# A change to a kernel

A Trainium2 kernel in raw Bass. Each change is traced through the code before it is run; then its result is given, and at the end why.

## The inputs

The reference program's inputs, by name, type and shape:

~~~text
x: float32 [3125, 256]
src: int32 [53125]
dst: int32 [53125]
L0_gnn_W1: float32 [256, 256]
L0_gnn_b1: float32 [256]
L0_gnn_W2: float32 [256, 256]
L0_gnn_b2: float32 [256]
L0_ffn_Wr: float32 [256, 8]
L0_ffn_br: float32 [8]
L0_ffn_ln_g: float32 [8, 256]
L0_ffn_ln_b: float32 [8, 256]
L0_ffn_W1: float32 [8, 256, 1024]
L0_ffn_b1: float32 [8, 1024]
L0_ffn_W2: float32 [8, 1024, 256]
L0_ffn_b2: float32 [8, 256]
L1_gnn_W: float32 [8, 256, 32]
L1_gnn_a: float32 [8, 160]
L1_ffn_gate_w: float32 [256, 16]
L1_ffn_gate_b: float32 [16]
L1_ffn_w1: float32 [16, 256, 512]
L1_ffn_b1: float32 [16, 512]
L1_ffn_w2: float32 [16, 512, 256]
L1_ffn_b2: float32 [16, 256]
L1_ffn_gamma: float32 [256]
L1_ffn_beta: float32 [256]
~~~

## The kernel

This version passes the check below. Parts that the changes do not touch are left out, as marked.

~~~python
import concourse.bass as bass
from concourse import mybir
from contextlib import ExitStack
F32 = mybir.dt.float32
BF16 = mybir.dt.bfloat16
FP16 = mybir.dt.float16
I32 = mybir.dt.int32
ALU = mybir.AluOpType
ACT = mybir.ActivationFunctionType
AX = mybir.AxisListType.X
P = 128
N, D, E = 3125, 256, 53125
# ... lines 13 to 91 left out
def idle_products(nc, c, bank, count):
    for _ in range(count):
        nc.tensor.matmul(bank[:, 0:4 * P].rearrange("p (r e) -> p r e", e=P), c["ones_b"][:, :], c["before_b"][:, :].unsqueeze(1).to_broadcast([P, 4, P]),
                         start=True, stop=True)
# ... lines 96 to 219 left out
        earlier = m.sb("earlier", [P, DEPTH, PIECE * P], FP16)
# ... lines 221 to 400 left out
                nc.tensor.matmul(ps_x[:, BINS:2 * BINS], c["before"][:, :], total[:, :], start=True, stop=True)
# ... lines 402 to 422 left out
                nc.vector.tensor_scalar(later_h[:, :], c["before"][:, :], -1.0, None, ALU.add).then_inc(named, 1)
# ... lines 424 to 563 left out
        nothing = m.sb("nothing", [P, QP], FP16)
# ... lines 565 to 729 left out
    return nc.values_load_multi_w_load_instructions(e["tiles"][0:1, bass.ds(first, count)], engines=[engine], min_val=0, max_val=NT - 1,
                                                    skip_runtime_bounds_check_because="tiles are held under NT when the table is made")[1]
def aggregate(nc, c, e, table, slot_d, acc, bring, lent):
    banks = HALF // 2
    BEFORE = PAIRS
    turns = Q // SLOTS
    with Names(nc, "sum0") as m:
        g = Gather(m, D, rows=[lent[0][:, s, :] if s < LENT else lent[1][:, s - LENT, :] for s in range(SLOTS)])
        pick = [lent[1][:, SLOTS - LENT + h * HALF * P // D:SLOTS - LENT + (h + 1) * HALF * P // D, :].rearrange("p r d -> p (r d)").rearrange("p (s q) -> p s q", q=P)
                for h in range(2)]
        ps = [m.ps(f"ps{i}") for i in range(banks)]
        apart, pick_ready, summed, added, tick = (m.sem(n) for n in ("apart", "pick_ready", "summed", "added", "tick"))
        slot_rows = m.sb("slot_rows", [P, -(-QP // P), P], FP16)
        passed = m.sb("passed", [P, QP + 1])
        ones_q = m.sb("ones_q", [P, QP])
        over = m.sb("over", [P, QP])
        count = m.sb("count", [P, QP], FP16)
        end_hot = m.sb("end_hot", [P, ENDS, P], FP16)
        end_chunk = m.sb("end_chunk", [P, ENDS, QP], FP16)
        within_ps, ends_ps = m.ps("within_ps"), m.ps("ends_ps")
        end_ready, end_placed, ends_kept = (m.sem(n) for n in ("end_ready", "end_placed", "ends_kept"))
        cleared = m.sem("cleared")
        ends_done, slots_ready, slots_turned, rows_kept, rows_out = (m.sem(n) for n in ("ends_done", "slots_ready", "slots_turned", "rows_kept", "rows_out"))
        groups = [(g, min(P, QP - g * P)) for g in range(-(-QP // P))]
        with nc.Block() as block:
            @block.sync
            def _(sp):
                sp.wait_ge(rows_kept, 1)
                for g, n in groups:
                    sp.dma_start(slot_d[g * P:g * P + n, :], slot_rows[0:n, g, :]).then_inc(rows_out, 16)
                sp.wait_ge(rows_out, 16 * len(groups))
                for n, part in enumerate(bring):
                    sp.wait_ge(summed, BEFORE + PAIRS * (n + 1))
                    part(sp)
            @block.gpsimd
            def _(pool):
                for k in range(Q):
                    if k >= SLOTS and k % 2 == 0:
                        pool.wait_ge(summed, BEFORE + (k - SLOTS) // 2 + 1)
                    pool.indirect_dma_start(out=g.rows[k % SLOTS], out_offset=None, in_=table[:, :],
                                            in_offset=bass.IndirectOffsetOnAxis(ap=e["slot_dst"][:, k:k + 1], axis=0)).then_inc(g.landed[k % SLOTS // 2], 16)
            @block.scalar
            def _(act):
                nc.scalar.activation(acc[:, :], c["ones"][:, 0:1].to_broadcast([P, NT * D]), ACT.Copy, scale=0.0).then_inc(cleared, 1)
                act.wait_ge(slots_ready, 1)
                with act.Fori(0, turns) as i:
                    for h in range(2):
                        act.wait_ge(summed, PAIRS * i + HALF // 2 * (h + 1))
                        act.sem_inc(tick, 1)
                        for s in range(HALF):
                            last = nc.scalar.activation(pick[h][:, s, :], c["count_f"][:, 0:P], ACT.Abs, scale=-1.0,
                                                        bias=e["slot_src"][:, bass.ds((2 * i + h) * HALF + s, 1)])
                        last.then_inc(apart, 1)
                        act.wait_ge(apart, 2 * i + h + 1)
                        act.sem_inc(tick, 1)
                        nc.scalar.activation(pick[h], pick[h], ACT.Relu, scale=-1.0, bias=c["ones"][:, 0:1]).then_inc(pick_ready, 1)
            @block.tensor
            def _(pe):
                pe.sem_inc(summed, BEFORE)
                for t in range(NT):
                    pe.wait_ge(end_ready, t + 1)
                    pe.sem_inc(tick, 1)
                    nc.tensor.matmul(within_ps[:, 0:QP], end_hot[:, t % ENDS, :], end_chunk[:, t % ENDS, :], start=(t == 0), stop=(t == NT - 1)).then_inc(end_placed, 1)
                pe.wait_ge(ends_kept, 1)
                nc.tensor.matmul(ends_ps[:, 0:QP], c["ones"][:, :], e["slot_src"][:, :], start=True, stop=True).then_inc(ends_done, 1)
                nc.tensor.matmul(within_ps[:, 0:QP], c["upto"][:, :], e["slot_src"][:, :], start=True, stop=True).then_inc(ends_done, 1)
                pe.wait_ge(slots_ready, 1)
                for group, n in groups:
                    last = nc.tensor.transpose(ends_ps[0:n, group * P:(group + 1) * P], e["slot_src"][:, group * P:group * P + n], c["ident"][:, :])
                last.then_inc(slots_turned, 1)
                with pe.Fori(0, turns) as i:
                    for s in range(SLOTS):
                        k, h = SLOTS * i + s, s // HALF
                        if s % HALF == 0:
                            pe.wait_ge(pick_ready, 2 * i + h + 1)
                        pair = (SLOTS // 2) * i + s // 2
                        if s % 2 == 0:
                            pe.wait_ge(g.landed[s // 2], 32 * i + 32)
                            pe.wait_ge(added, pair + 1)
                            pe.sem_inc(tick, 1)
# ... lines 810 to 815 stand in the diff
                    for j, tile in enumerate(pair):
                        ve.drain()
                        if j == 0:
                            ve.wait_ge(summed, BEFORE + k // 2 + 1)
                        mine = acc[:, bass.ds(tile * D, D)]
                        last = nc.vector.tensor_tensor(mine, mine, ps[s // 2 % banks][:, j * D:(j + 1) * D], ALU.add)
                    last.then_inc(added, 1)
                ve.sem_inc(added, banks)
                nc.vector.memset(ones_q[:, :], 1.0)
                nc.vector.memset(passed[:, 0:1], 0.0)
                ve.drain()
                nc.vector.tensor_tensor_scan(passed[:, 1:QP + 1], ones_q[:, :], ones_q[:, :], 0.0, ALU.mult, ALU.add)
                ve.drain()
                nc.vector.tensor_copy(count[:, :], passed[:, 0:QP])
                ve.drain()
                for t in range(NT):
                    s = t % ENDS
                    if t >= ENDS:
                        ve.wait_ge(end_placed, t - ENDS + 1)
                    nc.vector.tensor_scalar(end_hot[:, s, :], count[:, 0:P], e["end_r"][:, t:t + 1], None, ALU.is_equal)
                    nc.vector.tensor_scalar(end_chunk[:, s, :], count[:, :], e["end_q"][:, t:t + 1], None, ALU.is_equal).then_inc(end_ready, 1)
                ve.wait_ge(end_placed, NT)
                nc.vector.tensor_copy(e["slot_src"][:, :], within_ps[:, 0:QP]).then_inc(ends_kept, 1)
                nc.vector.tensor_scalar(over[:, :], e["slot_node"][:, :], float(NT - 1), float(P), ALU.min, ALU.mult)
                ve.drain()
                ve.wait_ge(ends_done, 2)
                nc.vector.tensor_tensor_scan(passed[:, 1:QP + 1], ones_q[:, :], ends_ps[:, 0:QP], 0.0, ALU.mult, ALU.add)
                nc.vector.tensor_tensor(over[:, :], within_ps[:, 0:QP], over[:, :], ALU.subtract)
                ve.drain()
                nc.vector.tensor_tensor(ones_q[:, :], over[:, :], passed[:, 0:QP], ALU.add)
                ve.drain()
                nc.vector.tensor_scalar(over[:, :], ones_q[:, :], float(P), -float(P + 1), ALU.is_ge, ALU.mult)
                ve.drain()
                nc.vector.tensor_tensor(e["slot_src"][:, :], ones_q[:, :], over[:, :], ALU.add).then_inc(slots_ready, 1)
                ve.drain()
                nc.vector.scalar_tensor_tensor(e["slot_node"][:, :], e["slot_node"][:, :], float(P + 1), e["slot_src"][:, :], ALU.mult, ALU.add)
                nc.vector.tensor_scalar(e["per"][:, :], e["degree"][:, :], 1.0, None, ALU.max)
                ve.drain()
                nc.vector.reciprocal(e["per"][:, :], e["per"][:, :])
                ve.wait_ge(slots_turned, 1)
                for group, n in groups:
                    last = nc.vector.tensor_copy(slot_rows[0:n, group, :], ends_ps[0:n, group * P:(group + 1) * P])
                last.then_inc(rows_kept, 1)
                ve.wait_ge(cleared, 1)
                for i in range(turns):
                    tiles = tiles_of(nc, nc.vector.engine, e, SLOTS * i, SLOTS)
                    for s in range(0, SLOTS, 2):
                        add_pair(SLOTS * i + s, s, tiles[s:s + 2])
                ve.wait_ge(added, banks + Q // 2)
def aggregate_saved(nc, c, e, acc, odd, weight, saved_d):
    banks = HALF // 2
    turns = Q // SLOTS
    FOUR = SLOTS // 4
    MINE = FOUR - 1
    with Names(nc, "sum1") as m:
        rows_in = m.sb("rows", [P, SLOTS, HROW])
        scaled = m.sb("scaled", [P, SLOTS, HROW])
        pick = m.sb("pick", [P, 4, FOUR, P])
        ps = [m.ps(f"ps{i}") for i in range(banks)]
        landed = [m.sem(f"landed{p}") for p in range(PAIRS)]
        apart, pick_ready, chosen, scaled_ready, summed, added, joined, weighed, tick = (
            m.sem(n) for n in ("apart", "pick_ready", "chosen", "scaled_ready", "summed", "added", "joined", "weighed", "tick"))
        count_ps = m.ps("count_ps")
        sums = (acc, odd)
        with nc.Block() as block:
            @block.sync
            def _(sp):
                def load(i, p):
                    h = p // (PAIRS // 2)
                    mine = slice(2 * p % HALF * HROW, (2 * p % HALF + 2) * HROW)
                    sp.dma_start(rows_in[:, 2 * p:2 * p + 2, :].rearrange("p s w -> p (s w)"),
                                 saved_d[bass.ds(2 * i + h, 1), :, mine].rearrange("o p w -> p (o w)")).then_inc(landed[p], 16)
                for p in range(PAIRS):
                    load(0, p)
                with sp.Fori(1, turns) as i:
                    for p in range(PAIRS):
                        sp.wait_ge(scaled_ready, PAIRS * i - PAIRS + p + 1)
                        load(i, p)
            @block.gpsimd
            def _(pool):
# ... lines 896 to 976 left out
def route(nc, layer, c, e, a, x, acc, r, w, gate, gate_bias, z_d, again, bring):
# ... lines 978 to 981 left out
    with Names(nc, f"route{tag}") as m:
# ... lines 983 to 1035 left out
        with nc.Block() as block:
# ... lines 1037 to 1083 left out
            def _(pe):
# ... lines 1085 to 1090 left out
                def multiply(n):
# ... lines 1092 to 1097 left out
                    idle_products(nc, c, total_ps[1], 1 if again else 2)
                idle_products(nc, c, total_ps[1], 8 if again else 28)
# ... lines 1100 to 1288 left out
def experts(nc, layer, c, a, acc, r, w, z_d, ys_d, ending):
# ... lines 1290 to 1294 left out
    with Names(nc, f"experts{tag}") as m:
# ... lines 1296 to 1317 left out
        with nc.Block() as block:
# ... lines 1319 to 1356 left out
            def _(pe):
# ... lines 1358 to 1386 left out
                idle_products(nc, c, out_ps[1], 12)
# ... lines 1388 to 1756 left out
def scores(nc, c, e, split, h_d, saved_d, slot_d, coef, score, node_t, change):
# ... lines 1758 to 1761 left out
    with Names(nc, "scores") as m:
# ... lines 1763 to 1790 left out
        with nc.Block() as block:
# ... lines 1792 to 1818 left out
            def _(pe):
# ... lines 1820 to 1835 left out
                def reduce(i, p, last_turn=False):
# ... lines 1837 to 1846 left out
                    if not last_turn:
                        idle_products(nc, c, idle_ps, 1)
# ... lines 1849 to 2191 left out
~~~

## The check

Each version is built for the chip and then run in the instruction-level simulator with its race detector on. The run must end, and the outputs must be finite and agree with the reference within bounds. A version can fail by a data race, a semaphore race, a deadlock, NaN or inf, wrong values, a read of memory that it has not written, or a refusal by the build. The simulator fills memory that was never written with NaN and refuses most reads of bytes that still belong to an earlier tile. The race detector takes semaphore waits and drains, with what follows from them, as order. Queue order serves between TensorE's matmuls and transposes, except in the row-tile case below; on another engine it does not order a compute instruction's write after an earlier compute instruction's read, whatever the distance. It also counts as data races, when nothing orders them, two engines on one PSUM bank and 32-partition quadrant, reads included; two matmuls from different row tiles of one tiling mode into one bank and quadrant; and two Pool instructions in which different Q7 cores both read or both write the same 16 partitions, the cores being counted from each operand's start partition. A wait on an engine's compute instruction covers its earlier compute instructions. Most reads of SBUF or PSUM bytes last written under another tensor's name are refused, padding included.

## Change 1, to the kernel above

~~~diff
--- before.py
+++ after.py
@@ -810,6 +810,7 @@
                         last = nc.tensor.matmul(ps[s // 2 % banks][:, s % 2 * D:(s % 2 + 1) * D], pick[h][:, s % HALF, :], g.rows[s], start=True, stop=True)
                         if s % 2 == 1:
                             last.then_inc(summed, 1)
+                            idle_products(nc, c, within_ps, 1)
             @block.vector
             def _(ve):
                 def add_pair(k, s, pair):
~~~

### Trace

1. The diff has one hunk, in `aggregate`, in the TensorE `Fori(0, turns)`. After `last.then_inc(summed, 1)`, under `if s % 2 == 1`, it adds `idle_products(nc, c, within_ps, 1)`. It touches PSUM `within_ps[:, 0:512]`, reads `c["ones_b"]` and `c["before_b"]`, and changes no semaphore.

2. Shape and legality. With `P = 128`, the output is `bank[:, 0:512]` seen as [128, 4, 128]. The moving operand is `before_b` broadcast to [128, 4, 128], and the stationary one is `ones_b`. That is 512 fp32 columns, exactly the 2 KiB bank that the Trainium skill sets as one matmul's limit. Is `within_ps` that wide? It is made by `m.ps("within_ps")` with no shape, the same form as `m.ps(f"ps{i}")`. The latter takes `s % 2 * D:(s % 2 + 1) * D` with `D = 256`, columns 0..511, so the default is at least 512 wide. The slice is in bounds.

3. Who reads `within_ps`? VectorE reads it twice: `tensor_copy(e["slot_src"], within_ps[:, 0:QP])`, which increments `ends_kept`, and `tensor_tensor(over, within_ps[:, 0:QP], over, subtract)`. Can the idle product overwrite the second before it is read? That read precedes `ve.drain()` and, later on the same engine, the write of `slot_src` with `.then_inc(slots_ready, 1)`. TensorE runs `pe.wait_ge(slots_ready, 1)` before the transposes, hence before turn 0. The read is finished by then.

4. Is there a later reader? In the printed add lines VectorE takes `ps[s // 2 % banks]` only. The end of the vector body copies `ends_ps`, not `within_ps`. ScalarE touches `pick`, `acc` and constants. Once `slots_ready` is 1, no other engine uses the bank, so its contents are dead and the bank-by-quadrant collision has no partner. The `ends_ps` copies may run beside the first idle products, but they are in a different PSUM tensor.

5. TensorE against itself. Turn 0, s=1: matmul s=1 into `ps[0]` columns 256..511 increments `summed`, then the idle product goes into `within_ps`. At s=3 the same happens with `ps[1 % banks]`. A middle turn i repeats this, and the last turn ends with one more idle product after the final increment. All the idle writes are full 128-row matmuls on one queue. PSUM writes land in issue order, and queue order is accepted here. `start=True` clears written bits in its own bank only, so the open sums in `ps[...]` are untouched; those matmuls are `start=True, stop=True` anyway.

6. Semaphore counts. Each pair adds one to `summed`, as before. The idle product has no increment, so `wait_ge(summed, BEFORE + k // 2 + 1)`, the Pool waits and the ScalarE waits see the same values. The increment rides on the real second matmul, whose completion also covers the first. The next instruction on TensorE is either the loop's next wait or a matmul. No wait depends on the idle product, so no cycle arises.

7. The final idle product of turn `turns-1` is not waited for inside this block. Can a later owner of the bank collide with it? A following reader on VectorE or ScalarE that needs a TensorE result in that bank waits on that later matmul, and the wait covers the earlier idle one. A first access by an engine writing PSUM directly is not traced here; the later blocks' opening lines are mostly left out. The SBUF operands it reads are constants under `c`, and nothing printed rewrites them.

8. Are `ones_b` and `before_b` written before `aggregate`? Their making falls in omitted lines. The helper takes the same `c` that `route`, `experts` and `scores` pass, and `aggregate` already uses `c["ones"]`, `c["upto"]` and `c["ident"]`. The place of the writes cannot be checked from the print. Even so, the product's value is never read into an output.

9. Pace. Each pair gains one 512-column product, and no wait counts time. Pool reuse of `g.rows` waits on `summed`, and the idle product reads neither `g.rows` nor `pick`, so it lengthens no buffer's life.

10. Weighing. The riskiest new access is the first idle write over `within_ps` after VectorE's subtract has read it. `pe.wait_ge(slots_ready, 1)`, with the increment placed after that read and a drain, closes it. What remains is the unseen creation of the bf16 constants and the unseen next access to the bank. Neither shows a failure in the printed lines, so the forecast is that the version passes.

Verdict before the run: it passes the check (chance of passing: 88 in 100).

### Result

The version passed the check. It also gave the right result on a Trainium2 chip.

## Why change 1 passed

A near version failed with a data race:

~~~text
PsumBankConflict: PSUM bank conflict (core 0): PE WRITE(sum0_ends_ps) and the earlier DVE READ(sum0_ends_ps) both use PSUM bank 6, partitions 0-31, and nothing orders them: the earlier instruction is DVE instruction #956 and engine PE is only synchronized with DVE instructions through #949.
Prior Instruction I-5306 : DVE TensorCopy out=[dt.float16@sum0_slot_rows_set+384:[[512, 64], [1, 128]]] in=[dt.float32@sum0_ends_ps_set+384:[[512, 64], [1, 128]]]  update:S[sum0_rows_kept]++1
[cut]
~~~

From that version to this one:

~~~diff
--- before.py
+++ after.py
@@ -811,5 +811,5 @@
                         if s % 2 == 1:
                             last.then_inc(summed, 1)
-                            idle_products(nc, c, ends_ps, 1)
+                            idle_products(nc, c, within_ps, 1)
             @block.vector
             def _(ve):
~~~

The easiest break is a TensorE write into a bank that VectorE is still reading. VectorE's last read of `within_ps` is `nc.vector.tensor_tensor(over[:, :], within_ps[:, 0:QP], over[:, :], ALU.subtract)`. Drains follow, and only then the `slot_src` write with `.then_inc(slots_ready, 1)`. TensorE passes `pe.wait_ge(slots_ready, 1)` before its first turn, so the bank has no reader left.

In the near version the idle product wrote `ends_ps`. VectorE reads that tensor after `slots_ready`: it waits for `slots_turned`, then copies `ends_ps` into `slot_rows` and increments `rows_kept`. Only SP waits on `rows_kept`. TensorE's `pe.wait_ge(added, pair + 1)` does not help at first, because `ve.sem_inc(added, banks)` was issued before the copies. The message names that pair: PE's write against the DVE TensorCopy, #956, with PE synchronized only through #949. That #949 is the increment behind `slots_ready` is likely; the message does not name it.

The deciding rule comes from the check and the PSUM skill page: two engines on one bank and 32-partition quadrant need an order, reads included. Every TensorE access to `within_ps` is on one queue, where PSUM writes land in issue order.

The trace in hindsight. The forecast was right. Step 3 decided it, by placing the last `within_ps` read before `slots_ready`; step 4 added that the `ends_ps` copies can overlap the idle products in another tensor, which is the near version's fault. Step 4 has a false phrase: "The end of the vector body copies `ends_ps`". The `turns` loop of `add_pair` and `ve.wait_ge(added, banks + Q // 2)` come after those copies; the conclusion stands. Its list for ScalarE, "`pick`, `acc` and constants", is also incomplete: the `ACT.Abs` activation takes its bias from `e["slot_src"]`, which VectorE computes, but that is not `within_ps`. Step 2 inferred the width of `m.ps`, and steps 7 and 8 rested on left-out lines about the next bank owner and the making of `ones_b` and `before_b`. The pass settles these doubts for the check, and the chip run gave the right result.

To carry over. When filler matmuls are added to a TensorE loop, find the reads and writes of the target PSUM bank by another engine and check that each is ordered with the fillers, for example by a TensorE wait or a barrier before the first filler that covers that access, not merely an earlier instruction of that engine, or by a barrier that covers the last filler, or by that engine's own wait for a TensorE matmul after the last filler.
